# A change to a kernel

A Trainium2 kernel in raw Bass for eight cores. Each change is traced through the code before it is run; then its result is given, and at the end why.

## The inputs

From the reference program:

~~~python
kernel_name = 'mk_decoder_preln_d4_seqx_r8_9e159d'
~~~

The reference program's inputs, by name, type and shape, before any split over the cores:

~~~text
x: float32 [8, 256, 128]
ctx_1024: float32 [8, 64, 128]
mask_1xSxS2_if1: int32 [1, 256, 64]
L0_attn_Wq: float32 [128, 128]
L0_attn_Wk: float32 [128, 128]
L0_attn_Wv: float32 [128, 128]
L0_attn_Wo: float32 [128, 128]
L0_attn_norm_w: float32 [16]
L0_xattn_Wq: float32 [128, 128]
L0_xattn_bq: float32 [128]
L0_xattn_Wk: float32 [128, 128]
L0_xattn_bk: float32 [128]
L0_xattn_Wv: float32 [128, 128]
L0_xattn_bv: float32 [128]
L0_xattn_Wo: float32 [128, 128]
L0_xattn_bo: float32 [128]
L0_ffn_weight: float32 [128, 128]
L0_ffn_bias: float32 [128]
L1_attn_W_kv: float32 [128, 32]
L1_attn_g_kv: float32 [32]
L1_attn_W_kdec: float32 [32, 128]
L1_attn_W_vdec: float32 [32, 128]
L1_attn_W_q: float32 [128, 64]
L1_attn_W_qdec: float32 [64, 128]
L1_attn_W_krope: float32 [128, 512]
L1_attn_W_qrope: float32 [64, 512]
L1_attn_W_o: float32 [128, 128]
L1_ffn_centroids: float32 [16, 128]
L1_ffn_expert_biases: float32 [16]
L1_ffn_Wr: float32 [16, 128, 128]
L1_ffn_br: float32 [16, 128]
L1_ffn_Ws: float32 [2, 128, 128]
L1_ffn_bs: float32 [2, 128]
L2_attn_q_proj_weight: float32 [128, 128]
L2_attn_k_proj_weight: float32 [128, 128]
L2_attn_v_proj_weight: float32 [128, 128]
L2_attn_o_proj_weight: float32 [128, 128]
L2_xattn_Wq: float32 [128, 128]
L2_xattn_bq: float32 [128]
L2_xattn_Wk: float32 [128, 128]
L2_xattn_bk: float32 [128]
L2_xattn_Wv: float32 [128, 128]
L2_xattn_bv: float32 [128]
L2_xattn_Wo: float32 [128, 128]
L2_xattn_bo: float32 [128]
L2_ffn_router_w: float32 [64, 128]
L2_ffn_e_bias: float32 [64]
L2_ffn_gate_w: float32 [64, 128, 64]
L2_ffn_up_w: float32 [64, 128, 64]
L2_ffn_down_w: float32 [64, 64, 128]
L2_ffn_sh_gate_w: float32 [128, 256]
L2_ffn_sh_up_w: float32 [128, 256]
L2_ffn_sh_down_w: float32 [256, 128]
L3_attn_wq: float32 [128, 128]
L3_attn_wk: float32 [128, 128]
L3_attn_wv: float32 [128, 128]
L3_attn_wo: float32 [128, 128]
L3_attn_norm1_w: float32 [128]
L3_attn_norm2_w: float32 [128]
L3_attn_w1: float32 [512, 128]
L3_attn_w2: float32 [128, 512]
L3_attn_w3: float32 [512, 128]
L3_xattn_Wq: float32 [128, 128]
L3_xattn_bq: float32 [128]
L3_xattn_Aq: float32 [16, 128]
L3_xattn_Bq: float32 [128, 16]
L3_xattn_Wf: float32 [256, 128]
L3_xattn_bf: float32 [256]
L3_xattn_Af: float32 [16, 128]
L3_xattn_Bf: float32 [256, 16]
L3_xattn_Wp: float32 [128, 128]
L3_xattn_bp: float32 [128]
L3_xattn_Ap: float32 [16, 128]
L3_xattn_Bp: float32 [128, 16]
L3_ffn_Wr: float32 [8, 128]
L3_ffn_W1: float32 [8, 512, 128]
L3_ffn_b1: float32 [8, 512]
L3_ffn_W2: float32 [8, 128, 512]
L3_ffn_b2: float32 [8, 128]
~~~

## The kernel

This version passes the check below. Parts that the changes do not touch are left out, as marked.

~~~python
from contextlib import ExitStack, contextmanager
import numpy as np
import concourse.bass as bass
from concourse import mybir
F32 = mybir.dt.float32
F32R = mybir.dt.float32r
BF16 = mybir.dt.bfloat16
I32 = mybir.dt.int32
ALU = mybir.AluOpType
ACT = mybir.ActivationFunctionType
X = mybir.AxisListType.X
ds = bass.ds
P = 128
ALL = 8
# ... lines 15 to 17 left out
ALL_TILES = ALL * T
# ... lines 19 to 125 left out
def linear_attention_and_cross(nc, net):
    H, D, G = 8, 16, 2
    J = H // G
    DUO, FIRST = 2, 4
    E1 = D + 1
    w, wx, w8 = net.weights["L0_attn"], net.weights["L0_xattn"], net.weights["L0_ffn"]["W"]
    CROSS, TT, PREPARE = ALL // DUO, DUO * T, ALL
# ... lines 133 to 136 left out
    with layer(nc, net, "l0a") as (sem, sb):
# ... lines 138 to 152 left out
        x_kT, x_vT, key_map = sb("x_kT", [P, ALL * C]), sb("x_vT", [P, ALL * C]), sb("key_map", [P, ALL * C])
        key_bias, masked_bias, row_keep = sb("key_bias", [P, ALL * C]), sb("masked_bias", [P, ALL, T, C]), sb("row_keep", [P, CROSS, TT, C])
        values = sb("values", [C, ALL, P])
# ... lines 156 to 173 left out
        kv_psum, kq_psum, kv_ready, kq_ready = sem("kv_psum"), sem("kq_psum"), sem("kv_ready"), sem("kq_ready")
# ... lines 175 to 179 left out
        V_READS, KQ_READS = 3, 3
# ... lines 181 to 186 left out
        kv_ps, w_ps = ps[:, 7, 0:3 * P], ps[:, 6, 0:3 * P]
        amax_ps = ps[:, 5, 0:P]
        ctx_ps, x_k_ps, x_v_ps, map_ps, bias_ps, values_ps = ps[:, 0, :], ps[:, 1, :], ps[:, 2, :], ps[:, 3, :], ps[:, 0, :], ps[0:C, 1:3, :]
        def x_hT_ps(c):
            return ps[:, 6 + c % 2, :]
        def x_s_ps(c):
            return ps[:, (0, 3)[c % 2], 0:TT * C]
        def x_pT_ps(c):
            return ps[0:C, 1 + c % 2, :]
        def x_y_ps(c):
            return ps[:, 4 + c % 2, :]
        with nc.Block(no_gpsimd_drain=True) as block:
            @block.gpsimd
            def _(pool):
                pool.memset(net.zeros_bf[:], 0.0).then_inc(zeroed, 1)
                pool.memset(v1[:], 0.0).then_inc(cleared, 1)
                pool.memset(state[:], 0.0).then_inc(cleared, 1)
                pool.wait_ge(cleared, 2)
                def counts(b):
                    pool.wait_ge(scaled, 1 if T * (b + 1) <= FIRST else 2)
                    if b > 1:
                        pool.wait_ge(o_psum, b - 1)
                    pool.tensor_copy(v1[:, b % 2, :, :, D:E1], net.rstd[:, b * T:(b + 1) * T].unsqueeze(2).unsqueeze(3).to_broadcast([P, T, H, 1])).then_inc(counted, 1)
                for b in range(2):
                    counts(b)
                for b in range(ALL):
                    duo = b // DUO
                    rows = slice(b % DUO * T * H, (b % DUO + 1) * T * H)
                    pool.wait_ge(raw_ready, b + 1)
                    if duo > 1:
                        pool.wait_ge(rms_step, rms_steps * (duo - 1))
                    pool.tensor_tensor(sq[:, duo % 2, rows], raw[:, duo % 2, rows], raw[:, duo % 2, rows], ALU.mult).then_inc(squared, 1)
                    if b + 2 < ALL:
                        counts(b + 2)
                    if b == 2:
                        make_constants(pool, net, made)
                    if b % DUO == DUO - 1:
                        pool.wait_ge(rms_step, rms_steps * (duo + 1))
                        pool.wait_ge(onT_psum, duo)
                        pool.tensor_tensor(on[:], raw[:, duo % 2, :, 0:D], rms[:].unsqueeze(2).to_broadcast([P, ROWS, D]), ALU.mult).then_inc(on_ready, 1)
                both = [m[:].unsqueeze(1).to_broadcast([P, DUO, T, C]) for m in (keep, penalty)]
                pool.wait_ge(mask_ready, 2)
                pool.wait_ge(map_ready, 2)
                for c in range(CROSS):
                    own = slice(DUO * c, DUO * (c + 1))
                    bias = key_bias[:, DUO * c * C:DUO * (c + 1) * C].rearrange("p (j c) -> p j c", j=DUO).unsqueeze(2).to_broadcast([P, DUO, T, C])
                    pool.tensor_tensor(masked_bias[:, own], bias, both[0], ALU.mult).then_inc(bias_step, 1)
                    pool.wait_ge(bias_step, c + 1)
                    pool.tensor_tensor(masked_bias[:, own], masked_bias[:, own], both[1], ALU.add).then_inc(masked_ready, 1)
                    pool.wait_ge(x_norm_step, norm_steps(EARLY) + (norm_steps(TT) if c == CROSS - 1 else 0))
                    scale = net.rstd[:, c * TT:(c + 1) * TT].rearrange("p (j t) -> p j t", j=DUO).unsqueeze(3).to_broadcast([P, DUO, T, C])
                    pool.tensor_tensor(row_keep[:, c].rearrange("p (j t) c -> p j t c", j=DUO), scale, both[0], ALU.mult).then_inc(keep_ready, 1)
                pool.wait_ge(ctx_ready, 1)
                for j in range(2):
                    pool.tensor_copy(net.ctxT2[:, :, j * C:(j + 1) * C], net.ctxT[:, 0:B * C].rearrange("p (b c) -> p b c", c=C)).then_inc(doubled, 1)
                for c in range(CROSS):
                    pool.wait_ge(x_tail_step, 3 * TT * (c + 1))
                    if c > 1:
                        pool.wait_ge(ends_ready, c - 1)
                    tiles = slice(c * TT, (c + 1) * TT)
                    pool.tensor_tensor(x_centred[:, c % 2], net.x[:, tiles, :], net.mean[:, tiles].unsqueeze(2).to_broadcast([P, TT, P]),
                                       ALU.subtract).then_inc(row_centred, 1)
                pool.wait_ge(doubled, 2)
            @block.tensor
            def _(pe):
                pe.wait_ge(zeroed, 1)
                keep_warm(pe, net, 14)
                pe.wait_ge(net.loaded["L0_attn"], 16)
                pe.wait_ge(centring_ready, 1)
                pe.matmul(w_ps[:, 0:2 * P], centring[:], w["Wkv"], start=True, stop=True)
                pe.matmul(w_ps[:, 2 * P:3 * P], centring[:], w["Wq"], start=True, stop=True).then_inc(w_psum, 1)
                w_k, w_kv, w_v, w_q = W[:, 0:P], W[:, 0:2 * P], W[:, P:2 * P], W[:, 2 * P:3 * P]
                def state_turn(b):
                    if b == 0:
                        pe.wait_ge(amax_ready, 1)
                        pe.transpose(amax_ps, amax[:].to_broadcast([P, P]), ident).then_inc(amax_psum, 1)
                    pe.wait_ge(counted, b + 1)
                    pe.wait_ge(kq_ready, KQ_READS * (b + 1))
                    pe.wait_ge(kv_ready, V_READS * (b + 1))
                    pe.matmul(state_ps.rearrange("p (h e) -> p h e", e=E1), k0[:, b % 2], v1[:, b % 2, 0, :, 0:E1],
# ... lines 267 to 272 stand in the diff
                            for i in range(4):
# ... lines 274 to 279 stand in the diff
                    pe.wait_ge(oT_ready, b + 1)
                    pe.wait_ge(raw_ready, b)
                    if b > DUO:
                        pe.wait_ge(tail_step, tail_steps * ((b - 1) // DUO - 1) + 1)
                    for t in range(T):
                        for g in range(G):
                            last = pe.transpose(oTT_ps[:, (t * G + g) * P:(t * G + g + 1) * P],
                                                oT[:, g * S + t * P:g * S + (t + 1) * P], ident)
                    last.then_inc(oTT_psum, 1)
                def project_turn(b):
                    pe.wait_ge(w_ready, 1)
                    pe.wait_ge(net.loaded[f"xT{b * X_LOADS // ALL}"], 16)
                    pe.wait_ge(kv_ready, V_READS * b)
                    tokens = [slice((b * T + t) * P, (b * T + t + 1) * P) for t in range(T)]
                    both = slice(b * S, (b + 1) * S)
                    pe.matmul(kv_ps[:, 0:2 * P], net.xT[:, tokens[0]], w_kv, start=True, stop=True)
                    pe.matmul(kv_ps[:, 2 * P:3 * P], net.xT[:, tokens[1]], w_v, start=True, stop=True).then_inc(kv_psum, 1)
                    pe.wait_ge(state_ready, b)
                    pe.matmul(kq_ps[:, 0:S], w_k, net.xT[:, both], start=True, stop=True)
                    pe.matmul(kq_ps[:, S:2 * S], w_q, net.xT[:, both], start=True, stop=True).then_inc(kq_psum, 1)
                def output_turn(b):
                    def products(g, t):
                        for j in range(J):
                            last = pe.matmul(o_ps[32 * j:32 * j + 32, g * S + t * P:g * S + (t + 1) * P], v1[:, b % 2, t, g * J + j, :],
                                             sT[:, t, g * J + j, :], start=(t == 0), stop=(t == 0 or g == G - 1))
                        return last
                    pe.wait_ge(oT_ready, b)
                    pe.wait_ge(s_ready, T * b + 1)
                    for g in range(G):
                        products(g, 0)
                    pe.wait_ge(state_ready, b + 1)
                    for g in range(G):
                        pe.matmul(o_ps[:, g * S + P:(g + 1) * S], state[:, g * J:(g + 1) * J, :].rearrange("p j e -> p (j e)"), q[:, b % 2, P:S],
                                  start=(g == 0), stop=False)
                    pe.wait_ge(s_ready, T * b + 2)
                    for g in range(G):
                        last = products(g, 1)
                    last.then_inc(o_psum, 1)
                def columns_turn(b):
                    if b % DUO == DUO - 1:
                        duo = b // DUO
                        pe.wait_ge(on_ready, duo + 1)
                        pe.wait_ge(raw_ready, min(b + 2, ALL))
                        for t in range(DUO * T):
                            last = pe.transpose(onT_ps[:, t * P:(t + 1) * P], on[:, t * H:(t + 1) * H, :].rearrange("p h d -> p (h d)"), ident)
                        last.then_inc(onT_psum, 1)
                def final_turn(b):
                    if b % DUO == DUO - 1:
                        pe.wait_ge(wo_ready, 1)
                        pe.wait_ge(onT_ready, b // DUO + 1)
                        for t in range(DUO * T):
                            last = pe.matmul(y_ps[:, t * P:(t + 1) * P], onT[:, t * P:(t + 1) * P], Wo[:], start=True, stop=True)
                        last.then_inc(y_psum, 1)
                def context_turn(_):
                    pe.wait_ge(net.loaded["ctx"], 16)
                    pe.wait_ge(net.loaded["L0_xattn"], 16)
                    pe.wait_ge(s_ready, T * ALL)
                    for n in range(ALL * C // P):
                        last = pe.transpose(ctx_ps[:, n * P:(n + 1) * P], net.ctx[:, n, :], ident)
                    last.then_inc(ctx_psum, 1)
                    pe.wait_ge(ctx_ready, 1)
                    pe.matmul(x_k_ps, wx["Wk"], net.ctxT[:], start=True, stop=True).then_inc(x_kv_psum, 1)
                    pe.matmul(x_v_ps, wx["Wv"], net.ctxT[:], start=True, stop=True).then_inc(x_kv_psum, 1)
                def map_turn(_):
                    pe.wait_ge(x_k_ready, 1)
                    pe.wait_ge(q_centred, 3)
                    pe.matmul(map_ps, WqT[:], x_kT[:], start=True, stop=True).then_inc(map_psum, 1)
                    pe.matmul(bias_ps, wx["bq"].to_broadcast([P, P]), x_kT[:], start=True, stop=True).then_inc(map_psum, 1)
                def values_turn(_):
                    pe.wait_ge(x_v_ready, 1)
                    for b in range(ALL):
                        last = pe.matmul(values_ps[:, b // 4, (b % 4) * P:(b % 4 + 1) * P], x_vT[:, b * C:(b + 1) * C], wx["Wo"], start=True, stop=True)
                    last.then_inc(values_psum, 1)
                def x_input_turn(c):
                    pe.wait_ge(tail_step, tail_steps * c + 1)
                    if c > 1:
                        pe.wait_ge(x_hT_ready, c - 1)
                    if c == 0:
                        pe.wait_ge(state_ready, ALL)
                    if c == 1:
                        pe.wait_ge(kv_ready, V_READS * ALL)
                    for t in range(TT):
                        last = pe.transpose(x_hT_ps(c)[:, t * P:(t + 1) * P], net.x[:, c * TT + t, :], ident)
                    last.then_inc(x_hT_psum, 1)
                def x_score_turn(c):
                    pe.wait_ge(x_hT_ready, c + 1)
                    if c == 0:
                        pe.wait_ge(map_ready, 2)
                    if c > 1:
                        pe.wait_ge(x_s_step, 2 * (c - 2) + 1)
                    for t in range(TT):
                        own = slice((DUO * c + t // T) * C, (DUO * c + t // T + 1) * C)
                        last = pe.matmul(x_s_ps(c)[:, t * C:(t + 1) * C], x_hT[:, c % 2, t * P:(t + 1) * P], key_map[:, own], start=True, stop=True)
                    last.then_inc(x_s_psum, 1)
                def x_probs_turn(c):
                    pe.wait_ge(x_p_ready, TT * (c + 1))
                    if c == 0:
                        pe.wait_ge(values_ready, 1)
                    if c > 1:
                        pe.wait_ge(x_pT_ready, c - 1)
                    for t in range(TT):
                        last = pe.transpose(x_pT_ps(c)[:, t * P:(t + 1) * P], x_p[:, c % 2, t, :], ident)
                    last.then_inc(x_pT_psum, 1)
                def x_output_turn(c):
                    pe.wait_ge(x_pT_ready, c + 1)
                    if c == 0:
                        pe.wait_ge(oT_ready, ALL)
                    if c == 1:
                        pe.wait_ge(tail_step, tail_steps * CROSS)
                    if c > 1:
                        pe.wait_ge(x_tail_step, 3 * TT * (c - 2) + TT)
                    for t in range(TT):
# ... lines 392 to 398 stand in the diff
            @block.scalar
            def _(act):
                def rows_turn(b):
                    duo = b // DUO
                    act.wait_ge(oTT_psum, b + 1)
                    if duo > 1:
                        act.wait_ge(on_ready, duo - 1)
                    act.copy(raw[:, duo % 2, b % DUO * T * H:(b % DUO + 1) * T * H],
                             oTT_ps.rearrange("p (h e) -> p h e", e=32)[:, :, 0:E1]).then_inc(raw_ready, 1)
                def project_turn(b):
                    def values():
                        act.wait_ge(kv_psum, b + 1)
                        act.wait_ge(scaled, 1 if T * (b + 1) <= FIRST else 2)
                        for t in range(T):
                            n = b * T + t
                            act.activation(v1[:, b % 2, t, :, 0:D], kv_ps[:, (t + 1) * P:(t + 2) * P].rearrange("p (h d) -> p h d", h=H), ACT.Copy,
                                           scale=rstd_squared[:, n:n + 1]).then_inc(kv_ready, 1)
                        act.copy(k0[:, b % 2], kv_ps[:, 0:P]).then_inc(kv_ready, 1)
                    if b > 0:
                        values()
                    act.wait_ge(kq_psum, b + 1)
                    for c in range(2):
                        act.activation(kz[:, b % 2, c, :], kq_ps[:, 0:S], ACT.Copy, scale=w["of_side"][:, c:c + 1]).then_inc(kq_ready, 1)
                    act.copy(q[:, b % 2], kq_ps[:, S:2 * S]).then_inc(kq_ready, 1)
                    if b == 0:
                        values()
                def output_turn(b):
                    act.wait_ge(o_psum, b + 1)
                    act.copy(oT[:], o_ps).then_inc(oT_ready, 1)
                def columns_turn(b):
                    if b % DUO == DUO - 1:
                        act.wait_ge(onT_psum, b // DUO + 1)
                        act.copy(onT[:], onT_ps).then_inc(onT_ready, 1)
                act.wait_ge(w_psum, 1)
                act.copy(W[:], w_ps).then_inc(w_ready, 1)
                act.wait_ge(net.loaded["L0_attn"], 16)
                act.activation(Wo[:], w["Wo"], ACT.Copy, scale=w["norm_w"]).then_inc(wo_ready, 1)
                act.wait_ge(cleared, 2)
                def context_turn(_):
                    act.wait_ge(ctx_psum, 1)
                    act.copy(net.ctxT[:], ctx_ps).then_inc(ctx_ready, 1)
                    act.wait_ge(net.loaded["L0_xattn"], 16)
                    act.wait_ge(x_kv_psum, 1)
                    act.activation(x_kT[:], x_k_ps, ACT.Identity, bias=wx["bk"]).then_inc(x_k_ready, 1)
                    act.wait_ge(x_kv_psum, 2)
                    act.activation(x_vT[:], x_v_ps, ACT.Identity, bias=wx["bv"]).then_inc(x_v_ready, 1)
                def map_turn(_):
                    act.wait_ge(map_psum, 1)
                    act.mul(key_map[:], map_ps, x_scale).then_inc(map_ready, 1)
                    act.wait_ge(map_psum, 2)
                    act.mul(key_bias[:], bias_ps, x_scale).then_inc(map_ready, 1)
                def x_input_turn(c):
                    act.wait_ge(x_hT_psum, c + 1)
                    if c > 1:
                        act.wait_ge(x_s_psum, c - 1)
                    act.copy(x_hT[:, c % 2], x_hT_ps(c)).then_inc(x_hT_ready, 1)
                def x_score_turn(c):
                    act.wait_ge(max_ready, c + 1)
                    if c > 1:
                        act.wait_ge(x_pT_psum, c - 1)
                        act.wait_ge(inverted, c - 1)
                    for t in range(TT):
                        act.activation(x_p[:, c % 2, t, :], x_s[:, c % 2, t, :], ACT.Exp, bias=nmax[:, c % 2, t:t + 1],
                                       accum_out=total[:, c % 2, t:t + 1]).then_inc(x_p_ready, 1)
                def x_probs_turn(c):
                    act.wait_ge(x_pT_psum, c + 1)
                    if c > 1:
                        act.wait_ge(x_y_psum, c - 1)
                    act.copy(x_pT[:, c % 2], x_pT_ps(c)).then_inc(x_pT_ready, 1)
                in_turns(act, [(-PREPARE - 3, x_probs_turn, CROSS),
                               (-1, rows_turn, ALL), (-PREPARE, context_turn, 1), (1, project_turn, ALL),
                               (-PREPARE - 1, map_turn, 1), (-PREPARE - 1, x_input_turn, CROSS),
                               (-2, columns_turn, ALL), (0, output_turn, ALL),
                               (-PREPARE - 2, x_score_turn, CROSS)])
            @block.vector
            def _(dve):
                dve.wait_ge(net.loaded["ident"], 16)
                dve.tensor_scalar(centring[:], ident, -1.0 / P, None, ALU.add).then_inc(centring_ready, 1)
                def scales(some, before):
                    norm_scales(dve, net, norm_step, some, before)
                    dve.wait_ge(norm_step, before + norm_steps(some.stop - some.start))
                    dve.tensor_scalar(floor[:, some], net.norm_a[:, some], LN_EPS, None, ALU.mult).then_inc(moments, 1)
                    dve.tensor_tensor(rstd_squared[:, some], net.rstd[:, some], net.rstd[:, some], ALU.mult).then_inc(scaled, 1)
                def statistics(first, last):
                    for n in range(first, last):
                        if n % (ALL_TILES // X_LOADS) == 0:
                            dve.wait_ge(net.loaded[f"x{n * X_LOADS // ALL_TILES}"], 16)
                        dve.bn_stats(net.stats[:, n, :], net.x[:, n, :]).then_inc(moments, 1)
                statistics(0, FIRST)
                dve.wait_ge(moments, FIRST)
                scales(slice(0, FIRST), 0)
                dve.wait_ge(net.loaded["L0_ffn"], 16)
                dve.tensor_reduce(amax[:], w8, X, ALU.max, apply_absolute_value=True).then_inc(amax_ready, 1)
                quantising = Steps(dve, quant_step, 0, SCALE_STEPS + 1 + QUANT_STEPS)
                dve.wait_ge(net.loaded["L0_attn"], 16)
                dve.wait_ge(cleared, 2)
                def scales_turn(b):
                    if b == 0:
                        statistics(FIRST, ALL_TILES)
                        dve.wait_ge(moments, ALL_TILES + 1)
                        scales(slice(FIRST, ALL_TILES), norm_steps(FIRST))
                        dve.wait_ge(moments, ALL_TILES + 2)
                def quantise_turn(b):
                    if b == 0:
                        dve.wait_ge(amax_psum, 1)
                        quantising.done(dve.tensor_reduce(amax_all[:], amax_ps, X, ALU.max))
                    elif b == 3:
                        quantising.settle()
                        fp8_scale(quantising, amax_all[:], w_scale[:], net.w_inverse[:])
                        quantising.done(dve.tensor_scalar(w_scaled[:], w8, w_scale[:], None, ALU.mult))
                        quantising.settle()
                        quantise(quantising, w_scaled[:], w_power[:], net.w_quantised[:])
                        quantising.close()
                def state_turn(b):
                    dve.wait_ge(state_psum, b + 1)
                    dve.wait_ge(o_psum, b)
                    dve.tensor_tensor(state[:, :, 0:E1], state_ps.rearrange("p (h e) -> p h e", e=E1),
                                      w["of_head16"].unsqueeze(2).to_broadcast([P, H, E1]), ALU.mult).then_inc(state_ready, 1)
                def diagonal_turn(b):
                    dve.wait_ge(s_psum, b + 1)
# ... lines 519 to 524 stand in the diff
                    duo = b // DUO
                    own = Steps(dve, rms_step, duo, rms_steps)
                    dve.wait_ge(squared, DUO * (duo + 1))
                    dve.wait_ge(on_ready, duo)
                    own.done(dve.tensor_reduce(var[:], sq[:, duo % 2, :, 0:D], X, ALU.add))
                    lowest = floor[:, duo * DUO * T:(duo + 1) * DUO * T].unsqueeze(2).to_broadcast([P, DUO * T, H])
                    own.done(dve.scalar_tensor_tensor(den[:].rearrange("p (n h) -> p n h", h=H), sq[:, duo % 2, :, D].rearrange("p (n h) -> p n h", h=H),
                                                      LN_EPS, lowest, ALU.mult, ALU.max))
                    own.settle()
                    own.done(dve.scalar_tensor_tensor(var[:], var[:], 1.0 / D, den[:], ALU.mult, ALU.add))
                    own.settle()
                    inverse_root(own, var[:], rms[:], tmp[:])
                    own.close()
                def final_turn(b):
                    if b % DUO == DUO - 1:
                        duo = b // DUO
                        own = Steps(dve, tail_step, duo, tail_steps)
                        dve.wait_ge(y_psum, duo + 1)
                        residual(own, net, duo, y_ps.rearrange("p (t d) -> p t d", d=P), DUO * T)
                        own.close()
                def x_scales(some, before):
                    norm_scales(dve, net, x_norm_step, some, before)
                def early_scales_turn(_):
                    dve.wait_ge(counted, ALL)
                    dve.wait_ge(tail_step, tail_steps * (CROSS - 1))
                    x_scales(slice(0, EARLY), 0)
                def mask_turn(_):
                    dve.wait_ge(net.loaded["mask"], 16)
                    dve.tensor_scalar(keep[:], net.mask[:], 0, None, ALU.not_equal).then_inc(mask_ready, 1)
                    dve.wait_ge(mask_ready, 1)
                    dve.tensor_scalar(penalty[:], keep[:], -1.0, 1.0e9, ALU.add, ALU.mult).then_inc(mask_ready, 1)
                def centre_turn(_):
                    dve.wait_ge(net.loaded["L0_xattn"], 16)
                    dve.bn_stats(q_mean[:, 0:6], wx["WqT"]).then_inc(q_centred, 1)
                    dve.wait_ge(q_centred, 1)
                    dve.bn_aggr(q_mean[:, 6:8], q_mean[:, 0:6]).then_inc(q_centred, 1)
                    dve.wait_ge(q_centred, 2)
                    dve.tensor_scalar(WqT[:], wx["WqT"], q_mean[:, 6:7], None, ALU.subtract).then_inc(q_centred, 1)
                def late_scales_turn(_):
                    dve.wait_ge(tail_step, tail_steps * CROSS)
                    x_scales(slice(EARLY, ALL_TILES), norm_steps(EARLY))
                def values_turn(_):
                    dve.wait_ge(values_psum, 1)
                    dve.tensor_tensor(values[:], values_ps.rearrange("c a (b d) -> c (a b) d", d=P),
                                      wx["bo"][0:C].unsqueeze(1).to_broadcast([C, ALL, P]), ALU.add).then_inc(values_ready, 1)
                def x_score_turn(c):
                    own = Steps(dve, x_s_step, c, 2)
                    by_row = x_s[:, c % 2].rearrange("p t c -> p (t c)")
                    dve.wait_ge(x_s_psum, c + 1)
                    dve.wait_ge(keep_ready, c + 1)
                    if c > 1:
                        dve.wait_ge(x_p_ready, TT * (c - 1))
                    own.done(dve.tensor_tensor(by_row, x_s_ps(c), row_keep[:, c].rearrange("p t c -> p (t c)"), ALU.mult))
                    own.settle()
                    dve.wait_ge(masked_ready, c + 1)
                    own.done(dve.tensor_tensor(by_row, by_row, masked_bias[:, DUO * c:DUO * (c + 1)].rearrange("p b t c -> p (b t c)"), ALU.add))
                    own.settle()
                    own.close()
                    dve.tensor_reduce(nmax[:, c % 2], x_s[:, c % 2], X, ALU.max, negate=True).then_inc(max_ready, 1)
                def x_final_turn(c):
                    dve.wait_ge(x_p_ready, TT * (c + 1))
                    dve.reciprocal(x_rden[:], total[:, c % 2, :]).then_inc(inverted, 1)
                    dve.wait_ge(inverted, c + 1)
                    dve.wait_ge(x_y_psum, c + 1)
                    own = Steps(dve, x_tail_step, c, 3 * TT)
                    for t in range(TT):
                        rows = net.x[:, c * TT + t, :]
                        own.done(dve.scalar_tensor_tensor(rows, x_y_ps(c)[:, t * P:(t + 1) * P], x_rden[:, t:t + 1], rows, ALU.mult, ALU.add))
                    for t in range(TT):
                        dve.wait_ge(x_tail_step, own.turn * own.per_turn + t + 1)
                        own.done(dve.bn_stats(net.stats[:, c * TT + t, :], net.x[:, c * TT + t, :]))
                    for t in range(TT):
                        dve.wait_ge(x_tail_step, own.turn * own.per_turn + TT + t + 1)
                        own.done(dve.bn_aggr(net.moments[:, c * TT + t, :], net.stats[:, c * TT + t, :]))
                    own.close()
                def ffn_scales(some, before):
                    own = Steps(dve, f_norm_step, 1, before)
                    v = net.norm_a[:, some]
                    own.done(dve.tensor_scalar(v, net.var[:, some], 1.0, LN_EPS, ALU.mult, ALU.add))
                    own.settle()
                    inverse_root(own, v, net.rstd[:, some], net.norm_b[:, some])
                def early_ffn_turn(_):
                    dve.wait_ge(x_tail_step, 3 * EARLY)
                    dve.wait_ge(keep_ready, CROSS)
                    ffn_scales(slice(0, EARLY), 0)
                def late_ffn_turn(_):
                    dve.wait_ge(x_tail_step, 3 * ALL_TILES)
                    ffn_scales(slice(EARLY, ALL_TILES), 1 + ROOT_STEPS)
                def x_ends_turn(c):
                    dve.wait_ge(row_centred, c + 1)
# ... lines 615 to 621 stand in the diff
SLOT = P // 2
EXPAND_AT = (1, 2, 4)
def in_turn(eng, steps, turns=B):
    leads = [lead for lead, _ in steps]
    for b in range(-max(0, *leads), turns - min(0, *leads)):
        for lead, step in steps:
            if 0 <= b + lead < turns:
                step(b + lead)
def is_first(b):
    return isinstance(b, int) and b == 0
RANK_Q, RANK_KV, ROPE, RANK_EPS = 64, 32, 32, 1e-6
def head_attention(nc, net, name, rows, pair_rope=False, latent=False):
    NARROW, WIDE = slice(0, P), slice(P, S)
    w = net.weights[name]
    ident, ident_bf = net.ident, net.ident_bf
    of_lane, ones_bf = net.of_lane, net.ones_bf
    scale = (D8 + (ROPE if latent else 0)) ** -0.5
    ps = net.psum
    with layer(nc, net, name) as (sem, sb):
        h, hT = sb("h", [P, T, P]), sb("hT", [P, S])
        qT, kT = sb("qT", [P, S]), sb("kT", [P, S])
        qz, kz = sb("qz", [P, 4, S]), sb("kz", [P, 4, S])
        p = sb("p", [P, 3, H16, P])
        nmax, rest = sb("nmax", [P, 4, H16]), sb("rest", [P, T, H16])
        mz = sb("mz", [P, T, 4 * P], BF16)
        oT = sb("oT", [P, T, 4 * P])
        rden, o = sb("rden", [P, T, H16, 1]), sb("o", [P, T, H16, D8])
        onT = sb("onT", [P, T, P])
        v1, mparts = net.v1, net.mparts
        if pair_rope:
            turned, across = sb("turned", [P, 2, S]), sb("across", [P, 2, S])
            W = sb("W", [P, 5, P])
            scaled = sem("scaled")
            q_w, q_across, k_w, k_across, v_w = (W[:, n, :] for n in range(5))
        elif latent:
            low, low_sq = sb("low", [P, S]), sb("low_sq", [P, T, RANK_KV])
            kv, kvT = sb("kv", [P, T, RANK_KV]), sb("kvT", [RANK_KV, S])
            power, power_root, power_tmp = sb("power", [P, T]), sb("power_root", [P, T]), sb("power_tmp", [P, T])
            Wkv = sb("Wkv", [RANK_KV, 2 * P])
            turned, across = sb("turned", [P, 2, 4, S]), sb("across", [P, 2, 4, S])
            q_rope, k_rope = sb("q_rope", [P, 4, S]), sb("k_rope", [P, 4, S])
            scaled, kv_psum, low_psum, low_ready, squared = sem("scaled"), sem("kv_psum"), sem("low_psum"), sem("low_ready"), sem("squared")
            root_step, kv_ready, kvT_psum, kvT_ready = sem("root_step"), sem("kv_ready"), sem("kvT_psum"), sem("kvT_ready")
            rope_psum, turned_ready, roped = sem("rope_psum"), sem("turned_ready"), sem("roped")
        else:
            q_w, k_w, v_w = w["Wq"], w["Wk"], w["Wv"]
        norm_step, h_ready, hT_psum, hT_ready = sem("norm_step"), sem("h_ready"), sem("hT_psum"), sem("hT_ready")
        k_psum, q_psum, v_psum = sem("k_psum"), sem("q_psum"), sem("v_psum")
        rope_step, q_ready, k_ready, kz_ready, qz_ready, v_ready = (
            sem("rope_step"), sem("q_ready"), sem("k_ready"), sem("kz_ready"), sem("qz_ready"), sem("v_ready"))
        s1_psum, s1_read, m_step, mT_psum, mz_ready = sem("s1_psum"), sem("s1_read"), sem("m_step"), sem("mT_psum"), sem("mz_ready")
        s2_psum, s2_read, o_psum, oT_ready, oTT_psum = sem("s2_psum"), sem("s2_read"), sem("o_psum"), sem("oT_ready"), sem("oTT_psum")
        inverted, on_ready, onT_psum, onT_ready, y_psum = sem("inverted"), sem("on_ready"), sem("onT_psum"), sem("onT_ready"), sem("y_psum")
        kept, tail_step = sem("kept"), sem("tail_step")
        hT_ps, q_ps, k_ps, v_ps = ps[:, 4, 0:S], ps[:, 5, :], ps[:, 6, :], ps[:, 7, 0:T * P]
        if latent:
            hT_ps, q_ps, k_ps, v_ps = ps[:, 6, 0:S], ps[:, 0, :], ps[:, 2, :], ps[:, 3, 0:T * P]
            kv_ps, low_ps, kvT_ps = ps[:, 5, 0:T * RANK_KV], ps[:, 7, 0:S], ps[0:RANK_KV, 1, 0:S]
            rope_ps = tuple(tuple(ps[:, at:at + 2, :].rearrange("p a (g s) -> p (a g) s", s=S) for at in banks) for banks in ((0, 2), (6, 4)))
        mT_ps = ps[:, 7, :].bitcast(BF16)[:, 0:4 * P]
        out_ps = (ps[:, 1, :], ps[:, 0, :])
        rows_ps = (ps[:, 3, :], ps[:, 2, :])
        cols_ps, y_ps = (ps[:, 5, 0:P], ps[:, 4, 0:P]), (ps[:, 7, 0:P], ps[:, 6, 0:P])
        def lane(i):
            return slice(32 * i, 32 * i + 32)
        with nc.Block(no_gpsimd_drain=True) as block:
            @block.gpsimd
            def _(pool):
                if latent:
                    pool.wait_ge(turned_ready, 2)
                    pool.tensor_tensor(k_rope[:], turned[:, 0], across[:, 0], ALU.add).then_inc(roped, 1)
                pool.wait_ge(q_ready, 1)
                pool.tensor_tensor(qz[:], qT[:].unsqueeze(1).to_broadcast([P, 4, S]), of_lane.unsqueeze(2).to_broadcast([P, 4, S]),
                                   ALU.mult).then_inc(qz_ready, 1)
                if pair_rope:
                    for t in range(T):
                        pool.tensor_scalar(net.y[:, t, :], net.x[:, t, :], net.mean[:, t:t + 1], net.rstd[:, t:t + 1],
                                           ALU.subtract, ALU.mult).then_inc(kept, 1)
            @block.tensor
            def _(pe):
# ... lines 702 to 743 left out
                def rows_turn(t):
# ... lines 745 to 828 left out
                rows_turn(1)
                rows_turn(0)
# ... lines 831 to 1751 left out
def quantised_linear(nc, net):
# ... lines 1753 to 1755 left out
    with layer(nc, net, "L0_ffn") as (sem, sb):
# ... lines 1757 to 1771 left out
        with nc.Block(no_gpsimd_drain=True) as block:
# ... lines 1773 to 1798 left out
            def _(dve):
# ... lines 1800 to 1811 left out
                def quantise_turn(b):
# ... lines 1813 to 1828 left out
                in_turn(dve, [(1, quantise_turn), (0, final_turn)], TURNS)
# ... lines 1830 to 1864 left out
def prologue(nc, net, held):
# ... lines 1866 to 1872 left out
    net.ctxT = keep("ctxT", [P, ALL * C], F32)
# ... lines 1874 to 1882 left out
def program(nc, inputs, fields, out, names=tuple(LAYERS)):
    with ExitStack() as held:
# ... lines 1885 to 1899 left out
        net.ctx = held.enter_context(nc.sbuf_tensor("ctx", [P, ALL * C // P, P], F32))
# ... lines 1901 to 2091 left out
~~~

## The check

Each version is built for the chip and then run in the instruction-level simulator with its race detector on. The run must end, and the outputs must be finite and agree with the reference within bounds. A version can fail by a data race, a semaphore race, a deadlock, NaN or inf, wrong values, a read of memory that it has not written, or a refusal by the build. The simulator fills memory that was never written with NaN and refuses most reads of bytes that still belong to an earlier tile.

## Change 1, to the kernel above

~~~diff
--- before.py
+++ after.py
@@ -267,6 +267,7 @@
                               start=True, stop=True).then_inc(state_psum, 1)
                 def diagonal_turn(b):
                     pe.wait_ge(s_ready, T * b)
+                    pe.wait_ge(kq_ready, KQ_READS * (b + 1))
                     for t in range(T):
                         tokens = slice(t * P, (t + 1) * P)
                         for c in range(2):
@@ -274,6 +275,13 @@
                                 last = pe.matmul(ps[:, i, (2 * t + c) * P:(2 * t + c + 1) * P], kz[lane(i), b % 2, c, tokens], q[lane(i), b % 2, tokens],
                                                  start=True, stop=True)
                     last.then_inc(s_psum, 1)
+                def open_turn(b):
+                    if b == 0:
+                        diagonal_turn(b)
+                        state_turn(b)
+                    else:
+                        state_turn(b)
+                        diagonal_turn(b)
                 def rows_turn(b):
                     if b == 0:
                         pe.wait_ge(quant_step, 1)
@@ -392,7 +400,7 @@
                         last = pe.matmul(x_y_ps(c)[:, t * P:(t + 1) * P], x_pT[:, c % 2, t * P:(t + 1) * P], values[:, DUO * c + t // T, :], start=True, stop=True)
                     last.then_inc(x_y_psum, 1)
                 in_turns(pe, [(-PREPARE - 2, x_score_turn, CROSS), (-PREPARE - 3, x_probs_turn, CROSS),
-                              (0, state_turn, ALL), (0, diagonal_turn, ALL), (-1, rows_turn, ALL),
+                              (0, open_turn, ALL), (-1, rows_turn, ALL),
                               (-PREPARE, context_turn, 1), (1, project_turn, ALL), (-PREPARE - 1, map_turn, 1), (-PREPARE - 1, x_input_turn, CROSS),
                               (-2, columns_turn, ALL), (-PREPARE - 1, values_turn, 1), (0, output_turn, ALL), (-2, final_turn, ALL),
                               (-PREPARE - 3, x_output_turn, CROSS)])
@@ -519,6 +527,13 @@
                     for t in range(T):
                         dve.tensor_tensor(sT[:, t].rearrange("p (a c) s -> p a c s", c=2), scores(t),
                                           tril_kq.unsqueeze(1).unsqueeze(1).to_broadcast([P, 4, 2, P]), ALU.mult).then_inc(s_ready, 1)
+                def open_turn(b):
+                    if b == 0:
+                        diagonal_turn(b)
+                        state_turn(b)
+                    else:
+                        state_turn(b)
+                        diagonal_turn(b)
                 def rows_turn(b):
                     if b % DUO != DUO - 1:
                         return
@@ -615,7 +630,7 @@
                     dve.tensor_reduce(net.ends[:, c * TT:(c + 1) * TT], x_centred[:, c % 2], X, ALU.max, apply_absolute_value=True).then_inc(ends_ready, 1)
                 in_turns(dve, [(-PREPARE - 2, x_score_turn, CROSS), (-PREPARE - 2, late_scales_turn, 1), (-PREPARE - CROSS - 3, late_ffn_turn, 1), (-PREPARE - 4, x_ends_turn, CROSS),
                                (-PREPARE - 3, x_final_turn, CROSS), (-PREPARE - CROSS - 1, early_ffn_turn, 1),
-                               (0, state_turn, ALL), (0, diagonal_turn, ALL), (0, quantise_turn, ALL), (0, scales_turn, ALL), (-PREPARE, early_scales_turn, 1), (-1, rows_turn, ALL),
+                               (0, open_turn, ALL), (0, quantise_turn, ALL), (0, scales_turn, ALL), (-PREPARE, early_scales_turn, 1), (-1, rows_turn, ALL),
                                (-PREPARE, mask_turn, 1), (-PREPARE + 1, centre_turn, 1), (-PREPARE - 1, values_turn, 1), (-2, final_turn, ALL)])
 H16, D8 = 16, 8
 PAIRS = H16 // 2
~~~

### Trace

1. Hunks in the diff's order.
 - Hunk 1 (PE `diagonal_turn`): adds `pe.wait_ge(kq_ready, KQ_READS * (b + 1))`. It touches semaphore `kq_ready`, the operands `kz`, `q` and PSUM banks 0 to 3.
 - Hunk 2 (PE): adds `open_turn`, which runs diagonal then state at b = 0 and state then diagonal otherwise. It touches `amax_ps` (bank 5), `state_ps`, `s_psum`, `state_psum`.
 - Hunk 3 (PE `in_turns`): two entries with lead 0 and count `ALL` become one `(0, open_turn, ALL)` in the same position.
 - Hunk 4 (DVE): adds an `open_turn` with the same order, touching `sT`, `state`, `s_ready`, `state_ready`.
 - Hunk 5 (DVE `in_turns`): the two entries become one in the same position.

2. Hunk 1. Does the diagonal at b = 0 read `kz` and `q` after they are written? The matmul reads `kz[lane(i), b % 2, c, tokens]` and `q[lane(i), b % 2, tokens]`. ACT writes them in `project_turn(0)`: two activations into `kz[:, 0, c, :]` and one copy into `q[:, 0]`, each with `.then_inc(kq_ready, 1)`. That is 3 increments, and `KQ_READS` is 3, so the wait is for 3 at b = 0, 6 at b = 1 and 24 at b = 7. Before the change, the same wait in `state_turn`, issued ahead of the diagonal on the PE, covered this. The added line covers it when that order is swapped. For b of 1 or more it repeats a wait already met. All increments of `kq_ready` come from ACT's queue, strict FIFO by the Trainium skill's TensorE page, so no other engine's increments can meet the count.

3. What else did the diagonal inherit from `state_turn(0)`'s earlier waits? They were `amax_ready` 1, `counted` 1, `kq_ready` 3 and `kv_ready` 3. `amax_ready` guards `amax`, which the diagonal does not read. `counted` and `kv_ready` guard `v1` and `k0`, also unread there. The only operands are `kz` and `q`, so the diagonal loses nothing it used.

4. Banks of the diagonal at b = 0. It writes `ps[:, i, (2 * t + c) * P:(2 * t + c + 1) * P]` for i in 0..3, t and c in 0..1, so columns 0 to 511 of banks 0 to 3. Each row tile i has its own bank, which is what the PSUM page of the Trainium skill asks of different row tiles. `pe.wait_ge(s_ready, 0)` is met trivially. Could another engine be in those banks? ACT at that time reads `kv_ps` in bank 7 in `values()`. DVE's earlier work before the loop is on SBUF tensors. `ctx_ps`, `x_k_ps` and the others in banks 0 to 3 belong to turns with lead `-PREPARE` or later, and `context_turn` waits `s_ready` `T * ALL`. The banks are free on the first trip.

5. Where does `state_ps` lie, and does moving its write matter? Its definition is among the lines left out. The printed waits bound it: `project_turn` waits `state_ready` b before writing `kq_ps`, and `x_input_turn(0)` waits `state_ready` `ALL` before bank 6. If it were in banks 0 to 3, the old order would have let the diagonal overwrite it with no wait on `state_ready`; the diagonal fills those four banks entirely. In the new order at b = 0 the state matmul follows the diagonal, and still waits `kq_ready` 3, so ACT's three reads of `kq_ps` are complete before the write. The next writer of `kq_ps`, `project_turn(1)`, waits `state_ready` 1, which DVE gives only after reading `state_ps`. That chain is intact.

6. `amax_ps`, bank 5. The transpose now goes after the diagonal. Its reader is DVE's `quantise_turn(0)`, with `dve.wait_ge(amax_psum, 1)`, placed after `open_turn`. Does anything use bank 5 before it? PE's `rows_turn(0)` waits `quant_step` 1 and comes a tick later. The move only delays the transpose behind the 16 matmuls of the diagonal.

7. Deadlock at b = 0, walked over the engines. PE: `project_turn(0)` in tick -1 gives `kv_psum` 1 and `kq_psum` 1, needing `w_ready`, `xT0` and zero counts. ACT: `project_turn(0)` with b = 0 skips `values()` first, gives `kq_ready` 3, then `values()` waits `scaled` 1, given by DVE before its loop, and gives `kv_ready` 3. PE: diagonal gives `s_psum` 1; `state_turn(0)` needs `amax_ready` (before DVE's loop), `counted` 1 (Pool, after `scaled` 1), `kq_ready` 3 and `kv_ready` 3. DVE: diagonal on `s_psum` 1 gives `s_ready` 2; state on `state_psum` 1 and `o_psum` 0 gives `state_ready` 1. PE's state does not depend on any DVE result of that turn. Next, PE's `project_turn(1)` needs `kv_ready` 3 and `state_ready` 1; `output_turn(0)` needs `s_ready` 1, `state_ready` 1, `s_ready` 2. DVE then does `quantise_turn(0)` on `amax_psum` 1 and `scales_turn(0)`, which gives `scaled` 2 for Pool's `counts(2)`. No cycle forms.

8. Should only one engine be swapped, the order would matter: PE's diagonal does not wait on DVE's state, and both sides test `b == 0` alike. A mixed order at b = 0 would not arise.

9. DVE at b = 0: does its diagonal lose a cover by running before state? It writes `sT`, whose readers are PE's `output_turn(b - 1)`. For b of 1 or more that is guarded by `dve.wait_ge(o_psum, b)` in `state_turn`, which still precedes the diagonal. At b = 0 no reader has run. Its input `tril_kq` comes from a line left out; the dropped chain through `state_psum` only added Pool's `counted`, ACT's `kv_ready` and DVE's own `amax_ready`, and DVE has itself waited `cleared` 2, `ident` and `L0_attn`. No printed writer of `tril_kq` hangs on those dropped signals.

10. `output_turn(0)` reads `v1[:, 0, 0]`. Its guards `counted` 1 and `kv_ready` 3 sit in `state_turn(0)`, which is still issued inside `open_turn` ahead of it. `state` is read after `state_ready` 1, and DVE wrote it after `cleared` 2.

11. Middle and last trips. At b = 3, state waits `counted` 4, `kq_ready` 12, `kv_ready` 12, then the diagonal waits `s_ready` 6 and `kq_ready` 12: the old sequence. At b = 7 the numbers are 8, 24, 24, 14. Reuse of `kz[:, 0]` by ACT at b = 2 waits `kq_psum` 3, whose matmul PE issues in tick 1 after `diagonal_turn(0)`. The TensorE page of the Trainium skill says matmuls start and end in program order, so those reads are finished.

12. Build side: `open_turn` takes b and sits in the same triple form `(lead, step, count)`. No new tensor, semaphore or operand shape appears, so space and operand legality do not change.

13. Weighing: no fault was found. The riskiest new access is PE's first read of `kz` and `q` ahead of `state_turn(0)`, closed by `pe.wait_ge(kq_ready, KQ_READS * (b + 1))`. The remaining doubt lies in the unprinted places of `state_ps` and `tril_kq`. The forecast is a pass.

Verdict before the run: it passes the check (chance of passing: 92 in 100).

### Result

The version passed the check. It also gave the right result on a Trainium2 chip.

## Why change 1 passed

A near version read memory that it had not written, or went out of bounds:

~~~text
RuntimeError: Attempt to read data for sbuf tensor l0a_kz (id: 57) accessed memory that's uninitialized
~~~

From that version to this one:

~~~diff
--- before.py
+++ after.py
@@ -268,4 +268,5 @@
                 def diagonal_turn(b):
                     pe.wait_ge(s_ready, T * b)
+                    pe.wait_ge(kq_ready, KQ_READS * (b + 1))
                     for t in range(T):
                         tokens = slice(t * P, (t + 1) * P)
~~~

The change could most easily have broken at b = 0. There the PE now runs `diagonal_turn(0)` before `state_turn(0)`, and its matmuls read `kz[lane(i), b % 2, c, tokens]` and `q[lane(i), b % 2, tokens]`. ACT writes both in `project_turn(0)`, with three increments of `kq_ready`. In the old order the wait `pe.wait_ge(kq_ready, KQ_READS * (b + 1))` inside `state_turn` came first on the PE queue and covered the diagonal too. The diagonal's own `pe.wait_ge(s_ready, T * b)` asks for 0 at b = 0 and holds nothing.

The added wait, for 3 at b = 0, restores the order. For b ≥ 1 `state_turn(b)` still runs first, so the line repeats a wait already met.

The near version differs by that one line. Its run stopped on `l0a_kz` "accessed memory that's uninitialized". The message names the tensor but not the reader. In the printed code of this layer only `diagonal_turn` reads `kz`, and for b ≥ 1 `state_turn(b)` still waits ahead of it, so the exposed read is the diagonal at b = 0.

The other guards stay: `output_turn(0)` is still issued after `state_turn(0)`, and `project_turn(1)` still waits `state_ready` 1. The deciding rule comes from the code: a consumer moved ahead of a turn loses the waits issued in that turn.

The trace in hindsight. Step 2 decided it: it found that `state_turn`'s wait had covered the diagonal, and counted 3 and 24 correctly.

Step 8 is false: "Should only one engine be swapped, the order would matter". At b = 0 neither PE turn waits on a DVE result of that turn, so the printed waits form no cycle in a mixed order; one engine would merely wait longer (not run).

Steps 5 and 9 rested on left-out lines, the places of `state_ps` and the writer of `tril_kq`. The passing run found no fault from either in the simulator, and the chip gave the right result.

To carry over. When a change reorders two turns on one engine's queue, list the waits of the turn that used to run first and check, at each trip where the order changes (here b = 0 alone), that the turn now ahead of it carries each one its operands need.
